# A change to a kernel

A Trainium2 kernel in raw Bass. Each change is traced through the code before it is run; then its result is given, and at the end why.

## The inputs

From the reference program:

~~~python
kernel_name = 'mk_adaln_ffn_d1_seqx_r8_1f7107'
~~~

The reference program's inputs, by name, type and shape:

~~~text
x: float32 [32, 32, 256]
itok_B_1_198: int32 [32]
L0_cond_weights: float32 [200, 32, 32]
L0_ffn_gate_w: float32 [256, 8]
L0_ffn_w1: float32 [8, 256, 1024]
L0_ffn_b1: float32 [8, 1024]
L0_ffn_w2: float32 [8, 1024, 256]
L0_ffn_b2: float32 [8, 256]
L0_ffn_wd: float32 [8, 256, 32]
L0_ffn_wu: float32 [8, 32, 256]
L0_ffn_sw1: float32 [256, 1024]
L0_ffn_sb1: float32 [1024]
L0_ffn_sw2: float32 [1024, 256]
L0_ffn_sb2: float32 [256]
L0_ffn_swd: float32 [256, 32]
L0_ffn_swu: float32 [32, 256]
~~~

## The kernel

This version passes the check below. Parts that the changes do not touch are left out, as marked.

~~~python
from contextlib import ExitStack
import concourse.bass as bass
from concourse import mybir
F32 = mybir.dt.float32
F32R = mybir.dt.float32r
BF16 = mybir.dt.bfloat16
I32 = mybir.dt.int32
U32 = mybir.dt.uint32
ALU = mybir.AluOpType
ACT = mybir.ActivationFunctionType
AX_X = mybir.AxisListType.X
P = 128
B, C, D = 32, 32, 256
T = B * C
NT = T // P
SPT = P // C
E, K = 8, 2
H = 4 * D
RANK = 32
CAP = int(T * 1.25 / E)
SLOTS = K * CAP
SHARED_SCALE = 0.2
KD = D // P
NF = H // P
HT = NF + 1
HALF = T // 2
HTILES = HALF // P
ROW = D + 4
VALUES = 3
ST = (SLOTS + P - 1) // P
ST_ROWS = [min(P, SLOTS - s * P) for s in range(ST)]
CHUNKS = 4
LATE_LO = 1
FC = H // CHUNKS
FT = NF // CHUNKS
FEW = 2 * P + P // 4
STEP = P // 8
COUNT_AT = 4
ROWS_FROM = E // 2
STEPS_AT = (2, 4)
SIZES = [FEW - STEP * sum(r >= s for s in STEPS_AT) for r in range(E)]
WARM_UP = 7
ACT_DIAG = 1
PAST_END = float(1 << 20)
N_BIAS1, N_SBIAS1 = E * NF, NF
N_BIAS = N_BIAS1 + N_SBIAS1
LOW = 3 * RANK
LOW_GATE = LOW + 2 * E
def build(nc, x, itok, cond_w, gate_w, w1, b1, w2, b2, wd, wu, sw1, sb1, sw2, sb2, swd, swu, out, slot_rows, cond_rows):
    with ExitStack() as ctx:
        def sb(name, shape, dt=F32):
            return ctx.enter_context(nc.sbuf_tensor(name, shape, dt))
        def bank(name):
            return ctx.enter_context(nc.psum_tensor(name, [P, 512], F32))
        def sem(name):
            return ctx.enter_context(nc.semaphore(name))
        hid_ps = [bank(f"hid_ps{i}") for i in range(3)]
        y_ps = [bank(f"y_ps{i}") for i in range(2)]
        turn_ps = [bank(f"turn_ps{i}") for i in range(2)]
        row_ps = bank("row_ps")
        ident = sb("ident", [P, P])
        before = sb("before", [P, P], BF16)
# ... lines 63 to 83 left out
        logits = sb("logits", [P, NT, E])
        expd = sb("expd", [P, NT, E])
# ... lines 86 to 105 left out
        slot_src = sb("slot_src", [P, E, ST], I32)
        gate_raw = sb("gate_raw", [P, KD, E])
        bias_rows = sb("bias_rows", [P, P])
        bias_t = sb("bias_t", [P, N_BIAS])
        less_high = sb("less_high", [P, 1])
        empty_row = sb("empty_row", [P, D])
        x_in = sb("x_in", [P, NT, D])
        cond_g = sb("cond_g", [B, C * C])
        cond_diag = sb("cond_diag", [P, NT, P])
        token_row = sb("token_row", [P, NT, D])
        base = sb("base", [P, NT, D])
        xct_h = sb("xct_h", [P, KD, T], F32R)
        xct_l = sb("xct_l", [P, KD, T], F32R)
# ... lines 119 to 130 left out
        w2_raw = sb("w2_raw", [P, NF, D])
# ... lines 132 to 134 left out
        wd_h = [sb(f"wd_h{i}", [P, KD, 3, RANK], F32R) for i in range(2)]
        wd_l = [sb(f"wd_l{i}", [P, KD, 3, RANK], F32R) for i in range(2)]
        w2_h = [sb(f"w2_h{i}", [P, NF, D], F32R) for i in range(2)]
        w2_l = [sb(f"w2_l{i}", [P, NF, D], F32R) for i in range(2)]
        wu_s = [sb(f"wu_s{i}", [P, D], F32R) for i in range(2)]
        gelu_f = sb("gelu_f", [P, 3, HALF])
        scores = gelu_f[0:2 * E, :, :].rearrange("p r n -> p (r n)")[:, 0:T]
        cond_t = gelu_f[0:C, :, :].rearrange("p r n -> p (r n)")[:, 0:C * B]
        hid_h = sb("hid_h", [P, NF, HALF], F32R)
        hid_l = sb("hid_l", [P, NF, HALF], F32R)
        low_s = sb("low_s", [P, HALF], F32R)
        itok_in = sem("itok_in")
        x_loaded = [sem(f"x_loaded{h}") for h in range(2)]
# ... lines 148 to 151 left out
        w2_in = sem("w2_in")
# ... lines 153 to 164 left out
        cond_turned = sem("cond_turned")
        diag_dve = sem("diag_dve")
        diag_act = sem("diag_act")
        xct_made = sem("xct_made")
        xct_hi = sem("xct_hi")
        xct_lo = sem("xct_lo")
        rows_made = sem("rows_made")
        rows_copied = sem("rows_copied")
        rows_zero = sem("rows_zero")
        low_ready = sem("low_ready")
        gate_hi = sem("gate_hi")
        gate_lo = sem("gate_lo")
        logits_made = sem("logits_made")
        scores_copied = sem("scores_copied")
        bias_turned = sem("bias_turned")
        bias_ready = sem("bias_ready")
        route = sem("route")
        centred = sem("centred")
        expd_made = sem("expd_made")
        chosen_made = sem("chosen_made")
# ... lines 185 to 200 left out
        w2_hi = sem("w2_hi")
        w2_lo = sem("w2_lo")
# ... lines 203 to 205 left out
        hid_gelu = sem("hid_gelu")
# ... lines 207 to 228 left out
        wd_v = wd.rearrange("e (k p) r -> e p k r", p=P)
        def hid_count(u, j):
            return u * HT + (j + 1)
        def hid_before(v):
            return v * HT
        def wd_pair(v, par):
            if v > 0:
                return wd_h[par][:, :, :, :], wd_l[par][:, :, :, :]
            return [w[:, :, 0:LOW].rearrange("p k (g r) -> p k g r", g=3) for w in (low_gate_h, low_gate_l)]
        def made_count(u, j):
            if u == 1 and j == 0:
                return 2
            return hid_count(u, j) + (1 if u == 0 and j > 0 else 0)
        def hid_ring(u):
            return hid_ps + [row_ps, y_ps[1]] if u == 0 else hid_ps
        def hid_bank(u, j):
            return turn_ps[1] if u == 1 and j == 0 else hid_ring(u)[j % len(hid_ring(u))]
        rows_bank = [y_ps[0], y_ps[1], row_ps]
        rows_tiles = [ST - 1] + list(range(ST - 1))
        TURNED_AT = 2
        def y_before(v):
            return 2 * HTILES + sum(KD if e < ROWS_FROM else ST for e in range(v - 2))
        block = ctx.enter_context(nc.Block())
        @block.sync
        def _(sp):
            at_rank = {}
            def load_first(v):
                if v == 1:
                    sp.wait_ge(order_known, 1)
                at_rank[v] = sp.value_load(order[0:1, v - 1:v], min_val=0, max_val=E - 1)
                e = at_rank[v]
                sp.wait_ge(w1_lo, v * CHUNKS)
                sp.dma_start(w1_raw[:, :, :], w1_v[e]).then_inc(w1_in, 16)
                sp.wait_ge(wd_lo, v)
                sp.dma_start(wd_raw[:, :, :], wd_v[e]).then_inc(wd_in, 16)
                sp.wait_ge(wu_lo, v)
                for g in range(3):
                    sp.dma_start(wu_raw[g * RANK:(g + 1) * RANK, :], wu[e]).then_inc(wu_in, 16)
                sp.dma_start(wu_raw[LOW:LOW + 2, :], b2[e].partition_broadcast(2)).then_inc(wu_in, 16)
            def load_second(v):
                sp.wait_ge(w2_lo, v * CHUNKS)
                sp.dma_start(w2_raw[:, :, :], w2_v[at_rank[v]]).then_inc(w2_in, 16)
            sp.dma_start(itok_col[:, :], itok.rearrange("(b a) -> b a", a=1)).then_inc(itok_in, 16)
            sp.dma_start(x_in[:, 0:HTILES, :], x_v[:, 0:HTILES, :]).then_inc(x_loaded[0], 16)
            sp.dma_start(gate_raw[:, :, :], gate_w.rearrange("(k p) e -> p k e", p=P)).then_inc(gate_in, 16)
            sp.dma_start(wd_raw[:, :, :], swd.rearrange("(k p) r -> p k r", p=P)).then_inc(wd_in, 16)
            sp.wait_ge(cond_in, 16)
            sp.dma_start(x_in[:, HTILES:NT, :], x_v[:, HTILES:NT, :]).then_inc(x_loaded[1], 16)
            sp.dma_start(w1_raw[:, :, H // 2:H], sw1_v[:, :, H // 2:H]).then_inc(w1b_in, 16)
            sp.dma_start(w2_raw[:, :, :], sw2.rearrange("(t p) f -> p t f", p=P)).then_inc(w2_in, 16)
            for g in range(3):
                sp.dma_start(wu_raw[g * RANK:(g + 1) * RANK, :], swu).then_inc(wu_in, 16)
            sp.wait_ge(rows_zero, 1)
            sp.dma_start(wu_raw[LOW:LOW + 2, :], sb2.partition_broadcast(2)).then_inc(wu_in, 16)
            for h in range(2):
                sp.wait_ge(rows_copied, (h + 1) * NT // 4)
                half = slice(h * HTILES, (h + 1) * HTILES)
                sp.dma_start(x_rows_v[:, half, :], token_row[:, half, :]).then_inc(x_rows_out[h], 16)
            load_first(1)
            load_second(1)
            sp.wait_ge(empty_made, 1)
            sp.dma_start(spare_v, empty_row[0:64, :].unsqueeze(1).to_broadcast([64, SLOTS // 64, D])).then_inc(spare_out, 16)
            for h in range(2):
                sp.wait_ge(base_done, (h + 1) * HTILES)
                sp.dma_start(out_v[:, h * HTILES:(h + 1) * HTILES, :],
                             base[:, h * HTILES:(h + 1) * HTILES, :]).then_inc(base_out, 16)
                if h == 0:
                    load_first(2)
                    load_second(2)
            for e in range(2, E):
                load_first(e + 1)
                load_second(e + 1)
            sp.wait_ge(spare_out, 16)
            sp.wait_ge(base_out, 32)
            sp.wait_ge(combined, 16 * ST * E)
        @block.gpsimd
        def _(pool):
# ... lines 306 to 334 left out
            def wd_hi_part(v, par):
                if v >= 2:
                    pool.wait_ge(hid_made, hid_before(v))
                pool.wait_ge(wd_in, 16 * (v + 1))
                pool.tensor_copy(wd_pair(v, par)[0], wd_raw[:, :, :].unsqueeze(2).to_broadcast(
                    [P, KD, 3, RANK])).then_inc(wd_hi, 1)
            def wu_hi_part(v, par):
                if v >= 2:
                    pool.wait_ge(y_made, y_before(v))
                pool.wait_ge(wu_in, 64 * (v + 1))
                pool.tensor_copy(wu_s[par][:, :], wu_raw[:, :]).then_inc(wu_hi, 1)
            def gather(e, par):
                if e >= 2:
                    pool.wait_ge(slots_turned, (e - 1) * KD)
                for s in range(ST):
                    n = ST_ROWS[s]
                    pool.indirect_dma_start(
                        out=slot_in[par][0:n, s, :], out_offset=None, in_=x_rows,
                        in_offset=bass.IndirectOffsetOnAxis(ap=slot_src[0:n, e, s:s + 1].bitcast(U32),
                                                            axis=0)).then_inc(slots_in[par], 16)
            def combine(e, par):
                pool.wait_ge(y_weighted, e * ST + 1)
                if e > 0:
                    pool.wait_ge(combined, e * (16 * ST))
                for i, s in enumerate(rows_tiles if e >= ROWS_FROM else range(ST)):
                    n = ST_ROWS[s]
                    if i > 0:
                        pool.wait_ge(y_weighted, e * ST + i + 1)
                    pool.indirect_dma_start(
                        out=out, out_offset=bass.IndirectOffsetOnAxis(ap=slot_tok[0:n, e, s:s + 1].bitcast(U32), axis=0),
                        in_=y_row[0:n, s, :], in_offset=None,
                        compute_op=ALU.add).then_inc(combined, 16)
            wd_hi_part(0, 0)
            wu_hi_part(0, 0)
            ranks = [0]
            def rank(ins):
                ranks[0] += 1
                ins.then_inc(ranking, 1)
                pool.wait_ge(ranking, ranks[0])
            def rank_experts():
# ... lines 375 to 409 left out
            def period(e, par, split=True):
                if split and e + 2 < E:
                    gather(e + 2, par)
                if split:
                    wd_hi_part(e + 2, par)
                    wu_hi_part(e + 2, par)
                if e == 1:
                    pool.wait_ge(base_out, 32)
                    pool.wait_ge(spare_out, 16)
                if e > 0:
                    combine(e - 1, 1 - par)
# ... lines 421 to 425 left out
        def _(act):
            act.dma_start(w1_raw[:, :, 0:H // 2], sw1_v[:, :, 0:H // 2]).then_inc(w1_in, 16)
            act.dma_start(bias_rows[0:N_BIAS1, :], b1.rearrange("e (t p) -> (e t) p", p=P)).then_inc(biases_in, 16)
            act.dma_start(bias_rows[N_BIAS1:N_BIAS1 + N_SBIAS1, :],
                          sb1.rearrange("(t p) -> t p", p=P)).then_inc(biases_in, 16)
            def w1_chunk(v, par, c):
                if c == 0:
                    act.wait_ge(w1_in, 16 * (v + 1))
                act.activation(w1_h[par][:, :, c * FC:(c + 1) * FC], w1_raw[:, :, c * FC:(c + 1) * FC],
                               ACT.Copy).then_inc(w1_hi, 1)
            def w2_chunk(v, par, c):
                if c == 0:
                    act.wait_ge(w2_in, 16 * (v + 1))
                    if v >= 2:
                        act.wait_ge(y_made, y_before(v))
                act.activation(w2_h[par][:, c * FT:(c + 1) * FT, :], w2_raw[:, c * FT:(c + 1) * FT, :],
                               ACT.Copy).then_inc(w2_hi, 1)
            act.wait_ge(gate_in, 16)
            act.activation(low_gate_h[:, :, LOW:LOW + E], gate_raw[:, :, :], ACT.Copy).then_inc(gate_hi, 1)
            for c in range(CHUNKS // 2):
                w1_chunk(0, 0, c)
            act.wait_ge(diag_zero, 1)
            act.wait_ge(cond_turned, 1)
            for g in range(SPT - ACT_DIAG, SPT):
                rows = slice(g * C, (g + 1) * C)
                act.activation(cond_diag[rows, :, rows], diag_v[:, g, :, :], ACT.Copy).then_inc(diag_act, 1)
            act.wait_ge(bias_turned, 1)
            act.activation(bias_t[:, :], row_ps[:, 0:N_BIAS], ACT.Copy).then_inc(bias_ready, 1)
            def xct_hi_half(h):
                for k in range(KD):
                    act.wait_ge(xct_made, h * KD + k + 1)
                    src = hid_ps[k] if h == 0 else turn_ps[k]
                    act.activation(xct_h[:, k, h * HALF:(h + 1) * HALF], src[:, :], ACT.Copy).then_inc(xct_hi, 1)
            row_banks = [y_ps[0], y_ps[1], row_ps, hid_ps[2]]
            def copy_rows(b):
                act.wait_ge(rows_made, b + 1)
                act.activation(token_row[:, 2 * b:2 * b + 2, :],
                               row_banks[b][:, :].rearrange("p (t f) -> p t f", t=2), ACT.Copy).then_inc(rows_copied, 1)
            xct_hi_half(0)
            act.wait_ge(w1b_in, 16)
            w1_chunk(0, 0, CHUNKS // 2)
            xct_hi_half(1)
            w1_chunk(0, 0, CHUNKS // 2 + 1)
            copy_rows(0)
            w2_chunk(0, 0, 0)
            copy_rows(1)
            w2_chunk(0, 0, 1)
            copy_rows(2)
            copy_rows(3)
            for c in range(CHUNKS // 2, CHUNKS):
                w2_chunk(0, 0, c)
            act.wait_ge(centred, 1)
            act.activation(expd[:, :, :], logits[:, :, :], ACT.Exp).then_inc(expd_made, 1)
            def gelu_tile(u, j, n, bias):
                act.wait_ge(hid_made, made_count(u, j))
                if u == 1 and j == 0:
                    act.wait_ge(y_made, HTILES)
                if u == 0 and j < 3:
                    pass
                else:
                    act.wait_ge(hid_split, hid_count(u, j) - 3)
                src = hid_bank(u, j)
                if j == 0:
                    act.activation(gelu_f[2 * RANK:3 * RANK, 0, 0:n], src[2 * RANK:3 * RANK, 0:n], ACT.Gelu)
                    act.activation(low_s[0:LOW, 0:n], src[0:LOW, 0:n], ACT.Gelu).then_inc(hid_gelu, 1)
                else:
                    act.activation(gelu_f[:, j % 3, 0:n], src[:, 0:n], ACT.Gelu, bias=bias(j - 1))
                    act.activation(hid_h[:, j - 1, 0:n], src[:, 0:n], ACT.Gelu, bias=bias(j - 1)).then_inc(hid_gelu, 1)
            def slots_hi_part():
                for k in range(KD):
                    act.activation(xs_h[:, k, :], turn_ps[k][:, 0:SLOTS], ACT.Copy).then_inc(slots_hi, 1)
            shared_bias = lambda f: bias_t[:, N_BIAS1 + f:N_BIAS1 + f + 1]
            for j in range(HT):
                gelu_tile(0, j, HALF, shared_bias)
                if j == COUNT_AT:
                    act.wait_ge(pos_made, 1)
                    act.activation(used_raw[:, :, :], turn_ps[0][:, NT * K * E:(NT + 1) * K * E].rearrange(
                        "p (k e) -> p k e", k=K), ACT.Copy).then_inc(used_copied, 1)
            for j in range(HT):
                gelu_tile(1, j, HALF, shared_bias)
                if j % 2 == 1:
                    w1_chunk(1, 1, j // 2)
            for c in range(CHUNKS):
                w2_chunk(1, 1, c)
            act.wait_ge(slots_turned, KD)
            slots_hi_part()
            act.wait_ge(bias_sorted, 1)
            def period(e, par, split=True):
                for j in range(HT):
                    gelu_tile(e + 2, j, SLOTS, lambda f: bias_s[:, e, f:f + 1])
                if split:
                    for c in range(CHUNKS):
                        w1_chunk(e + 2, par, c)
                        if c == 1:
                            act.wait_ge(slots_turned, e * KD + 2 * KD)
                            slots_hi_part()
                    for c in range(CHUNKS):
                        w2_chunk(e + 2, par, c)
                for m in range(KD if e < ROWS_FROM else 0):
                    act.wait_ge(y_made, 2 * HTILES + (e * KD + (m + 1)))
                    act.activation(y_t[:, m, :], y_ps[m][:, 0:SLOTS], ACT.Copy).then_inc(y_copied, 1)
            period(0, 0)
            for e in range(1, E - 1):
                period(e, e % 2)
            period(7, 1, split=False)
        @block.vector
        def _(dve):
            dve.memset(wu_raw[LOW:P, :], 0.0).then_inc(rows_zero, 1)
            dve.memset(cond_diag[:, :, :], 0.0).then_inc(diag_zero, 1)
            dve.memset(less_high[:, :], 0.0)
            dve.memset(low_s[LOW:P, :].bitcast(F32), 0.0).then_inc(low_ready, 1)
            dve.wait_ge(low_ready, 1)
            dve.memset(less_high[RANK:2 * RANK, :], -1.0)
            dve.memset(less_high[LOW:LOW + 1, :], -1.0)
# ... lines 540 to 543 left out
            dve.tensor_tensor(low_gate_h[:, :, LOW + E:LOW_GATE], gate_raw[:, :, :],
                              low_gate_h[:, :, LOW:LOW + E].bitcast(F32), ALU.subtract).then_inc(gate_lo, 1)
            def w1_chunk(c, par, v):
                dve.wait_ge(w1_hi, v * CHUNKS + c + 1)
                cols = slice(c * FC, (c + 1) * FC)
                dve.tensor_tensor(w1_l[par][:, :, cols], w1_raw[:, :, cols], w1_h[par][:, :, cols].bitcast(F32),
                                  ALU.subtract).then_inc(w1_lo, 1)
            def w2_chunk(c, par, v):
                dve.wait_ge(w2_hi, v * CHUNKS + c + 1)
                rows = slice(c * FT, (c + 1) * FT)
                dve.tensor_tensor(w2_l[par][:, rows, :], w2_raw[:, rows, :], w2_h[par][:, rows, :].bitcast(F32),
                                  ALU.subtract).then_inc(w2_lo, 1)
            def wd_part(par, v):
                dve.wait_ge(wd_hi, v + 1)
                hi, lo = wd_pair(v, par)
                dve.tensor_tensor(lo, wd_raw[:, :, :].unsqueeze(2).to_broadcast([P, KD, 3, RANK]), hi.bitcast(F32),
                                  ALU.subtract).then_inc(wd_lo, 1)
            def wu_part(par, v):
                dve.wait_ge(wu_hi, v + 1)
                dve.wait_ge(low_ready, 2)
                dve.scalar_tensor_tensor(out=wu_s[par][:, :], in0=wu_s[par][:, :].bitcast(F32), scalar=less_high[:, 0:1],
                                         in1=wu_raw[:, :], op0=ALU.mult, op1=ALU.add).then_inc(wu_lo, 1)
            def split_tile(u, j, n):
                dve.wait_ge(hid_gelu, hid_count(u, j))
                if j == 0:
                    lo = slice(2 * RANK, 3 * RANK)
                    dve.tensor_tensor(low_s[lo, 0:n], gelu_f[lo, 0, 0:n], low_s[lo, 0:n].bitcast(F32),
                                      ALU.subtract).then_inc(hid_split, 1)
                else:
                    dve.tensor_tensor(hid_l[:, j - 1, 0:n], gelu_f[:, j % 3, 0:n], hid_h[:, j - 1, 0:n].bitcast(F32),
                                      ALU.subtract).then_inc(hid_split, 1)
# ... lines 575 to 583 left out
            def xct_lo_half(h):
                for k in range(KD):
                    dve.wait_ge(xct_hi, h * KD + k + 1)
                    src = hid_ps[k] if h == 0 else turn_ps[k]
                    cols = slice(h * HALF, (h + 1) * HALF)
                    dve.tensor_tensor(xct_l[:, k, cols], src[:, :], xct_h[:, k, cols].bitcast(F32),
                                      ALU.subtract).then_inc(xct_lo, 1)
            def copy_scores(h):
                dve.wait_ge(hid_made, made_count(h, 0))
                dve.tensor_copy(scores[:, h * HALF:(h + 1) * HALF], hid_bank(h, 0)[LOW:LOW_GATE, :]).then_inc(scores_copied, 1)
            xct_lo_half(0)
            w1_chunk(CHUNKS // 2, 0, 0)
            xct_lo_half(1)
            copy_scores(0)
            w1_chunk(CHUNKS // 2 + 1, 0, 0)
            copy_scores(1)
            for c in range(CHUNKS // 2):
                w2_chunk(c, 0, 0)
            steps = [0]
            def step(ins):
                steps[0] += 1
                ins.then_inc(route, 1)
                dve.wait_ge(route, steps[0])
            def over_e(ap):
                return ap.unsqueeze(2).to_broadcast([P, NT, E])
# ... lines 609 to 611 left out
            step(dve.tensor_reduce(top[:, :], logits[:, :, :], AX_X, ALU.max))
            dve.tensor_tensor(logits[:, :, :], logits[:, :, :], over_e(top[:, :]), ALU.subtract).then_inc(centred, 1)
            def choose(k):
                if k == 0:
                    dve.wait_ge(expd_made, 1)
                    step(dve.tensor_reduce(denom[:, :], expd[:, :, :], AX_X, ALU.add))
                    step(dve.reciprocal(denom[:, :], denom[:, :]))
                    dve.wait_ge(consts, 11)
                else:
                    step(dve.scalar_tensor_tensor(out=expd[:, :, :], in0=chosen[:, :, 0, :], scalar=-4.0,
                                                  in1=expd[:, :, :], op0=ALU.mult, op1=ALU.add))
                step(dve.tensor_reduce(top[:, :], expd[:, :, :], AX_X, ALU.max))
                step(dve.tensor_tensor(is_top[:, :, :], expd[:, :, :], over_e(top[:, :]), ALU.is_equal))
                step(dve.tensor_tensor(is_top[:, :, :], is_top[:, :, :], rank_of[:, :, :], ALU.mult))
                step(dve.tensor_reduce(best[:, :], is_top[:, :, :], AX_X, ALU.max))
                step(dve.tensor_tensor(chosen[:, :, k, :], rank_of[:, :, :], over_e(best[:, :]), ALU.is_equal))
                step(dve.tensor_tensor(weight[:, :, k], top[:, :], denom[:, :], ALU.mult))
            def make_values():
                dve.engine_nop().then_inc(chosen_made, 1)
                step(dve.tensor_copy(values[:, :, :, 1].bitcast(F32R), weight[:, :, :]))
                step(dve.tensor_tensor(values[:, :, :, 2], weight[:, :, :], values[:, :, :, 1], ALU.subtract))
            def place_tokens():
                dve.wait_ge(pos_made, 1)
                step(dve.tensor_scalar(used[:, :, :], turn_ps[0][:, NT * K * E:(NT + 1) * K * E].rearrange(
                    "p (k e) -> p k e", k=K), float(CAP), None, ALU.min))
                step(dve.tensor_tensor(is_top[:, :, :], used[:, 0:1, :].to_broadcast([P, NT, E]),
                                       chosen[:, :, 1, :], ALU.mult))
                step(dve.tensor_reduce(best[:, :], is_top[:, :, :], AX_X, ALU.add))
                step(dve.tensor_tensor(picked[:, :, :, :],
                                       turn_ps[0][:, 0:NT * K * E].rearrange("p (t k e) -> p t k e", t=NT, k=K),
                                       chosen[:, :, :, :], ALU.mult))
                step(dve.tensor_reduce(pos[:, :, :], picked[:, :, :, :], AX_X, ALU.add))
                step(dve.tensor_scalar(slot_f[:, :, :], pos[:, :, :], float(CAP), PAST_END, ALU.is_ge, ALU.mult))
                step(dve.tensor_tensor(pos[:, :, 1], pos[:, :, 1], best[:, :], ALU.add))
                step(dve.tensor_tensor(slot_of[:, :, :], pos[:, :, :], slot_f[:, :, :], ALU.add))
                step(dve.tensor_scalar(tile_past[:, :, :], slot_of[:, :, :], float(P), None, ALU.is_ge))
                step(dve.scalar_tensor_tensor(out=tile_of[:, :, :], in0=slot_of[:, :, :], scalar=float(2 * P),
                                              in1=tile_past[:, :, :], op0=ALU.is_ge, op1=ALU.add))
                dve.scalar_tensor_tensor(out=place_of[:, :, :], in0=tile_of[:, :, :], scalar=-float(P),
                                         in1=slot_of[:, :, :], op0=ALU.mult, op1=ALU.add).then_inc(places_known, 1)
# ... lines 652 to 664 left out
            def value_tokens():
                for k in range(K):
                    dve.tensor_tensor(key_values[k],
                                      keyed[:, :, k, :, :].rearrange("p t e s -> p t (e s)").unsqueeze(2).to_broadcast(
                                          [P, NT, VALUES, E * ST]),
                                      values[:, :, k, :].unsqueeze(3).to_broadcast([P, NT, VALUES, E * ST]),
                                      ALU.mult).then_inc(keyed_made, 1)
                step(dve.tensor_tensor(used_by[:, :], used[:, 0, :], used[:, 1, :], ALU.add))
                for i in range(len(STEPS_AT)):
                    step(dve.tensor_tensor(used_by[:, :], used_by[:, :], steps_down[:, i, :], ALU.add))
                dve.tensor_reduce(most_used[:, :], used_by[:, :], AX_X, ALU.max).then_inc(used_known, 1)
            def sort_biases():
                picks = y_t[:, :, :].rearrange("p k n -> p (k n)")[:, 0:E * NF * E].rearrange("p (r f e) -> p r f e", r=E, f=NF)
                dve.tensor_tensor(picks, bias_t[:, 0:N_BIAS1].rearrange("p (e f) -> p f e", e=E).unsqueeze(1).to_broadcast(
                    [P, E, NF, E]), has_rank[:, :, :].unsqueeze(2).to_broadcast([P, E, NF, E]), ALU.mult).then_inc(bias_picked, 1)
                dve.wait_ge(bias_picked, 1)
                dve.tensor_reduce(bias_s[:, :, :], picks, AX_X, ALU.add).then_inc(bias_sorted, 1)
            def side_data():
                dve.wait_ge(map_made, 1)
                turned = turn_ps[1][:, 0:VALUES * E * ST].rearrange("p (v e s) -> p v e s", v=VALUES, e=E)
                token = turned[:, 0, :, :]
                dve.tensor_scalar(slot_src[:, :, :], token, -1.0, 0.0, ALU.add, ALU.max)
                dve.tensor_scalar(slot_free[:, :, :], token, 0.0, None, ALU.is_equal).then_inc(side_math, 1)
                dve.tensor_copy(slot_w[:, :, :], turned[:, 1, :, :]).then_inc(side_math, 1)
                dve.wait_ge(side_math, 2)
                dve.tensor_tensor(slot_row[:, :, :], slot_free[:, :, :], spare_row[:, :, :], ALU.mult).then_inc(side_math, 1)
                dve.tensor_tensor(slot_w[:, :, :], slot_w[:, :, :], turned[:, 2, :, :], ALU.add)
                dve.wait_ge(side_math, 3)
                dve.scalar_tensor_tensor(out=slot_tok[:, :, :], in0=token, scalar=-1.0, in1=slot_row[:, :, :],
                                         op0=ALU.add, op1=ALU.add).then_inc(slots_sided, 1)
            def shared_row(t):
                dve.wait_ge(y_made, t + 1)
                dve.scalar_tensor_tensor(out=base[:, t, :], in0=y_ps[t % 2][:, 0:D], scalar=SHARED_SCALE,
                                         in1=x_in[:, t, :], op0=ALU.mult, op1=ALU.add).then_inc(base_done, 1)
            def slots_lo_part(e):
                for k in range(KD):
                    dve.wait_ge(slots_hi, e * KD + (k + 1))
                    dve.tensor_tensor(xs_l[:, k, :], turn_ps[k][:, 0:SLOTS], xs_h[:, k, :].bitcast(F32),
                                      ALU.subtract).then_inc(slots_lo, 1)
            def weigh_rows(e, par):
                if e > 0:
                    dve.wait_ge(combined, e * (16 * ST))
                dve.wait_ge(slots_sided, 1)
                for s in range(ST):
                    n = ST_ROWS[s]
                    dve.wait_ge(y_turned, e * ST + (1 if s == 0 else ST))
                    src = y_ps[0][0:n, 0:D] if s == 0 else row_ps[0:n, (s - 1) * D:s * D]
                    dve.tensor_scalar(y_row[0:n, s, :], src, slot_w[0:n, e, s:s + 1], None,
                                      ALU.mult).then_inc(y_weighted, 1)
            def weigh_made(e):
                dve.wait_ge(combined, e * (16 * ST))
                dve.wait_ge(slots_sided, 1)
                for i, s in enumerate(rows_tiles):
                    n = ST_ROWS[s]
                    dve.wait_ge(y_made, y_before(e + 2) + (i + 1))
                    dve.tensor_scalar(y_row[0:n, s, :], rows_bank[s][0:n, 0:D], slot_w[0:n, e, s:s + 1], None,
                                      ALU.mult).then_inc(y_weighted, 1)
            choose(0)
            choose(1)
            make_values()
            for j in range(HT):
                split_tile(0, j, HALF)
                if j == 0:
                    wu_part(0, 0)
                if j == 2 or j == 3:
                    w2_chunk(CHUNKS // 2 + j - 2, 0, 0)
            place_tokens()
            for t in range(HTILES):
                shared_row(t)
                if t == 0:
                    key_tokens()
                if t == 1:
                    value_tokens()
            for j in range(HT):
                split_tile(1, j, HALF)
                if j % 2 == 1:
                    w1_chunk(j // 2, 1, 1)
                if j == 5:
                    side_data()
                if j == 6:
                    wd_part(1, 1)
                    wu_part(1, 1)
            for t in range(HTILES, NT):
                shared_row(t)
                if t == HTILES:
                    w2_chunk(0, 1, 1)
# ... lines 751 to 756 left out
            w2_chunk(3, 1, 1)
            def period(e, par, rows=True, split=True):
                if e == E - 1:
                    weigh_made(e - 1)
                for j in range(HT):
                    split_tile(e + 2, j, SLOTS)
                    if rows and j == 3 and e < E - 1:
                        if e - 1 < ROWS_FROM:
                            weigh_rows(e - 1, 1 - par)
                        else:
                            weigh_made(e - 1)
                    if rows and 2 <= j < LATE_LO + 2 and e < E - 1:
                        w2_chunk(CHUNKS - LATE_LO - 2 + j, 1 - par, e + 1)
                    if e == E - 1 and 1 <= j <= CHUNKS:
                        w2_chunk(j - 1, 1 - par, e + 1)
                if split:
                    for c in range(CHUNKS):
                        w1_chunk(c, par, e + 2)
                        if c == 1:
                            wd_part(par, e + 2)
                            wu_part(par, e + 2)
                            slots_lo_part(e + 1)
                    for c in range(CHUNKS - LATE_LO if e + 2 < E else 0):
                        w2_chunk(c, par, e + 2)
# ... lines 781 to 786 left out
        def _(pe):
            def three(out_ap, l_h, l_l, r_h, r_l, start, stop):
                pe.matmul(out_ap, l_h, r_h, start=start, stop=False)
                pe.matmul(out_ap, l_h, r_l, start=False, stop=False)
                return pe.matmul(out_ap, l_l, r_h, start=False, stop=stop)
# ... lines 792 to 796 left out
            pe.wait_ge(biases_in, 32)
            pe.transpose(row_ps[:, 0:N_BIAS], bias_rows[0:N_BIAS, :], ident[0:N_BIAS, 0:N_BIAS]).then_inc(bias_turned, 1)
            for h in range(2):
                pe.wait_ge(diag_dve, SPT - ACT_DIAG)
                pe.wait_ge(diag_act, ACT_DIAG)
                pe.wait_ge(x_loaded[h], 16)
                for k in range(KD):
                    dst = hid_ps[k] if h == 0 else turn_ps[k]
                    for t in range(HTILES):
                        ins = pe.matmul(dst[:, t * P:(t + 1) * P], x_in[:, h * HTILES + t, k * P:(k + 1) * P],
                                        cond_diag[:, h * HTILES + t, :], start=True, stop=True)
                    ins.then_inc(xct_made, 1)
            def make_rows(b):
                for t in (2 * b, 2 * b + 1):
                    ins = pe.matmul(row_banks[b][:, (t % 2) * D:(t % 2 + 1) * D], cond_diag[:, t, :], x_in[:, t, :],
                                    start=True, stop=True)
                ins.then_inc(rows_made, 1)
            def gate_tokens():
                pe.wait_ge(scores_copied, 2)
                for t in range(NT):
                    ins = pe.transpose(turn_ps[0][:, t * 2 * E:(t + 1) * 2 * E], scores[:, t * P:(t + 1) * P],
                                       ident[0:2 * E, 0:2 * E])
                ins.then_inc(logits_made, 1)
            pe.wait_ge(bias_ready, 1)
            row_banks = [y_ps[0], y_ps[1], row_ps, hid_ps[2]]
            def count_before():
                pe.wait_ge(chosen_made, 1)
                flat = chosen[:, :, :, :].rearrange("p t k e -> p (t k e)")
                w = K * E
                for s in range(NT, 0, -1):
                    pe.matmul(turn_ps[0][:, s * w:(NT + 1) * w], ones[:, :], flat[:, 0:(NT + 1 - s) * w],
                              start=(s == NT), stop=False, skip_group_check=True)
                ins = pe.matmul(turn_ps[0][:, 0:NT * w], before[:, :], flat, start=False, stop=True,
                                skip_group_check=True)
                ins.then_inc(pos_made, 1)
            def hidden(u, j, par, v, x_h, x_l, cols, n):
                if j > 0 and (j - 1) % FT == 0:
                    pe.wait_ge(w1_lo, v * CHUNKS + ((j - 1) // FT + 1))
                if j == 0:
                    pe.wait_ge(wd_lo, v + 1)
                if u < 2 and j == 0:
                    pe.wait_ge(gate_lo, 1)
                    pe.wait_ge(xct_lo, (u + 1) * KD)
                elif u > 0 or j >= len(hid_ring(0)):
                    pe.wait_ge(hid_gelu, hid_count(u, j) - len(hid_ring(u)))
                m = P if j > 0 else LOW if u > 1 else LOW_GATE
                dst = hid_bank(u, j)[0:m, 0:n]
                for k in range(KD):
                    if j == 0 and u < 2:
                        l_h, l_l = low_gate_h[:, k, :], low_gate_l[:, k, :]
                    elif j == 0:
                        l_h, l_l = (w[:, k, :, :].rearrange("p g r -> p (g r)") for w in (wd_h[par], wd_l[par]))
                    else:
                        l_h, l_l = (w[:, k, (j - 1) * P:j * P] for w in (w1_h[par], w1_l[par]))
                    ins = three(dst, l_h, l_l, x_h[:, k, cols], x_l[:, k, cols], k == 0, k == KD - 1)
                ins.then_inc(hid_made, 1)
            def shared_out(h, t):
                n = h * HTILES + t
                if t == 0:
                    pe.wait_ge(w2_lo, CHUNKS)
                    pe.wait_ge(wu_lo, 1)
                    pe.wait_ge(hid_split, h * HT + 1)
                if n >= 2:
                    pe.wait_ge(base_done, n - 1)
                else:
                    pe.wait_ge(rows_copied, NT // 2)
                dst = y_ps[n % 2][:, 0:D]
                cols = slice(t * P, (t + 1) * P)
                pe.matmul(dst, low_s[:, cols], wu_s[0][:, :], start=True, stop=False)
                for f in range(NF):
                    if t == 0:
                        pe.wait_ge(hid_split, h * HT + (f + 2))
                    ins = three(dst, hid_h[:, f, cols], hid_l[:, f, cols], w2_h[0][:, f, :], w2_l[0][:, f, :],
                                False, f == NF - 1)
                ins.then_inc(y_made, 1)
            def expert_out(e, m, par, size):
                v = e + 1
                if m == 0:
                    pe.wait_ge(w2_lo, v * CHUNKS + CHUNKS)
                    pe.wait_ge(wu_lo, v + 1)
                    if e == 0:
                        pe.wait_ge(base_done, 2 * HTILES)
                    else:
                        pe.wait_ge(y_weighted, e * ST)
# ... lines 881 to 911 left out
            def turn_slots(e, par, tiles):
                pe.wait_ge(slots_in[par], (e // 2 + 1) * 16 * ST)
                if e == 0:
                    pe.wait_ge(consts, 11)
                    pe.wait_ge(slots_sided, 1)
                else:
                    pe.wait_ge(slots_lo, e * KD)
                for k in range(KD):
                    for s in range(tiles):
                        ins = pe.transpose(turn_ps[k][:, s * P:(s + 1) * P], slot_in[par][:, s, k * P:(k + 1) * P],
                                           ident[:, :])
                    ins.then_inc(slots_turned, 1)
            def turn_results(e):
# ... lines 925 to 927 left out
                for m in range(KD):
                    if m > 0:
                        pe.wait_ge(y_copied, e * KD + (m + 1))
                    for s in range(ST):
# ... lines 932 to 935 left out
                        if m == KD - 1:
                            ins.then_inc(y_turned, 1)
            def map_slots():
                pe.wait_ge(keyed_made, K)
                for k in range(K):
                    for t in range(NT):
                        pe.wait_ge(at_place_made, k * NT + t + 1)
                        ins = pe.matmul(turn_ps[1][:, 0:VALUES * E * ST], at_place[:, t, k, :],
                                        key_values[k][:, t, :, :].rearrange("p v g -> p (v g)"),
                                        start=(k == 0 and t == 0), stop=(k == K - 1 and t == NT - 1))
                ins.then_inc(map_made, 1)
            half_cols = [slice(h * HALF, (h + 1) * HALF) for h in range(2)]
            hidden(0, 0, 0, 0, xct_h, xct_l, half_cols[0], HALF)
            make_rows(0)
            hidden(1, 0, 0, 0, xct_h, xct_l, half_cols[1], HALF)
            make_rows(1)
            gate_tokens()
            make_rows(2)
            make_rows(3)
            for h in range(2):
                cols = half_cols[h]
                for j in range(1, HT):
                    if h == 0 and j == 2:
                        pe.wait_ge(rows_copied, NT // 2)
                    hidden(h, j, 0, 0, xct_h, xct_l, cols, HALF)
                    if h == 0 and j == COUNT_AT:
                        count_before()
                    if h == 1 and j == 5:
                        map_slots()
                for t in range(HTILES):
                    shared_out(h, t)
                    if h == 1 and t == 1:
                        turn_slots(0, 0, ST)
            def experts(sizes):
                for e, size in enumerate(sizes):
                    other = (e + 1) % 2
# ... lines 972 to 989 left out
_INS = ["x", "itok_B_1_198", "L0_cond_weights", "L0_ffn_gate_w", "L0_ffn_w1", "L0_ffn_b1", "L0_ffn_w2", "L0_ffn_b2",
        "L0_ffn_wd", "L0_ffn_wu", "L0_ffn_sw1", "L0_ffn_sb1", "L0_ffn_sw2", "L0_ffn_sb2", "L0_ffn_swd", "L0_ffn_swu"]
def kernel(**inputs):
# ... lines 993 to 997 left out
    for name in _INS:
        a = np.ascontiguousarray(inputs[name])
        arrays[f"in_{name}"] = a
        args.append(nc.dram_tensor(f"in_{name}", a.shape, mybir.dt.from_np(a.dtype), kind="ExternalInput").ap())
    out = nc.dram_tensor("out_rows", (T + SLOTS, D), F32, kind="ExternalOutput").ap()
    slot_rows = nc.dram_tensor("slot_rows", (E * SLOTS, ROW), F32, kind="Internal").ap()
    cond_rows = nc.dram_tensor("cond_rows", (B, C * C), F32, kind="Internal").ap()
# ... lines 1005 to 1008 left out
~~~

## The check

Each version is built for the chip and then run in the instruction-level simulator with its race detector on. The run must end, and the outputs must be finite and agree with the reference within bounds. A version can fail by a data race, a semaphore race, a deadlock, NaN or inf, wrong values, a read of memory that it has not written, or a refusal by the build. The simulator fills memory that was never written with NaN and refuses most reads of bytes that still belong to an earlier tile.

## Change 1, to the kernel above

~~~diff
--- before.py
+++ after.py
@@ -35,7 +35,9 @@
 FT = NF // CHUNKS
 FEW = 2 * P + P // 4
 STEP = P // 8
-COUNT_AT = 4
+COUNT_AT = 7
+EXP_AT = 2
+MAP_AT = 6
 ROWS_FROM = E // 2
 STEPS_AT = (2, 4)
 SIZES = [FEW - STEP * sum(r >= s for s in STEPS_AT) for r in range(E)]
@@ -109,6 +111,7 @@
         bias_t = sb("bias_t", [P, N_BIAS])
         less_high = sb("less_high", [P, 1])
         empty_row = sb("empty_row", [P, D])
+        warm_act = sb("warm_act", [P, 1])
         x_in = sb("x_in", [P, NT, D])
         cond_g = sb("cond_g", [B, C * C])
         cond_diag = sb("cond_diag", [P, NT, P])
@@ -138,7 +141,8 @@
         w2_l = [sb(f"w2_l{i}", [P, NF, D], F32R) for i in range(2)]
         wu_s = [sb(f"wu_s{i}", [P, D], F32R) for i in range(2)]
         gelu_f = sb("gelu_f", [P, 3, HALF])
-        scores = gelu_f[0:2 * E, :, :].rearrange("p r n -> p (r n)")[:, 0:T]
+        scores = token_row[0:2 * E, :, :].rearrange("p t f -> p (t f)")[:, 0:T]
+        xct_f = base[:, :, :].rearrange("p t f -> p (t f)").rearrange("p (k n) -> p k n", k=KD)
         cond_t = gelu_f[0:C, :, :].rearrange("p r n -> p (r n)")[:, 0:C * B]
         hid_h = sb("hid_h", [P, NF, HALF], F32R)
         hid_l = sb("hid_l", [P, NF, HALF], F32R)
@@ -168,9 +172,11 @@
         xct_made = sem("xct_made")
         xct_hi = sem("xct_hi")
         xct_lo = sem("xct_lo")
+        xct_summed = sem("xct_summed")
         rows_made = sem("rows_made")
         rows_copied = sem("rows_copied")
         rows_zero = sem("rows_zero")
+        warm_set = sem("warm_set")
         low_ready = sem("low_ready")
         gate_hi = sem("gate_hi")
         gate_lo = sem("gate_lo")
@@ -240,9 +246,10 @@
                 return 2
             return hid_count(u, j) + (1 if u == 0 and j > 0 else 0)
         def hid_ring(u):
-            return hid_ps + [row_ps, y_ps[1]] if u == 0 else hid_ps
+            return hid_ps + [row_ps, y_ps[1], y_ps[0]] if u == 0 else hid_ps
         def hid_bank(u, j):
             return turn_ps[1] if u == 1 and j == 0 else hid_ring(u)[j % len(hid_ring(u))]
+        token_bank = [row_ps] + hid_ps
         rows_bank = [y_ps[0], y_ps[1], row_ps]
         rows_tiles = [ST - 1] + list(range(ST - 1))
         TURNED_AT = 2
@@ -365,6 +372,16 @@
                         in_=y_row[0:n, s, :], in_offset=None,
                         compute_op=ALU.add).then_inc(combined, 16)
             wd_hi_part(0, 0)
+            for h in range(2):
+                cols = slice(h * HALF, (h + 1) * HALF)
+                for k in range(KD):
+                    pool.wait_ge(xct_lo, h * KD + k + 1)
+                    pool.tensor_tensor(xct_f[:, k, cols], xct_h[:, k, cols].bitcast(F32), xct_l[:, k, cols].bitcast(F32),
+                                       ALU.add).then_inc(xct_summed, 1)
+            pool.wait_ge(w2_in, 16)
+            for c in range(CHUNKS):
+                pool.tensor_copy(w2_h[0][:, c * FT:(c + 1) * FT, :],
+                                 w2_raw[:, c * FT:(c + 1) * FT, :]).then_inc(w2_hi, 1)
             wu_hi_part(0, 0)
             ranks = [0]
             def rank(ins):
@@ -440,6 +457,8 @@
                         act.wait_ge(y_made, y_before(v))
                 act.activation(w2_h[par][:, c * FT:(c + 1) * FT, :], w2_raw[:, c * FT:(c + 1) * FT, :],
                                ACT.Copy).then_inc(w2_hi, 1)
+            act.wait_ge(warm_set, 1)
+            act.activation(warm_act[:, :], warm_act[:, :], ACT.Gelu)
             act.wait_ge(gate_in, 16)
             act.activation(low_gate_h[:, :, LOW:LOW + E], gate_raw[:, :, :], ACT.Copy).then_inc(gate_hi, 1)
             for c in range(CHUNKS // 2):
@@ -456,26 +475,15 @@
                     act.wait_ge(xct_made, h * KD + k + 1)
                     src = hid_ps[k] if h == 0 else turn_ps[k]
                     act.activation(xct_h[:, k, h * HALF:(h + 1) * HALF], src[:, :], ACT.Copy).then_inc(xct_hi, 1)
-            row_banks = [y_ps[0], y_ps[1], row_ps, hid_ps[2]]
             def copy_rows(b):
                 act.wait_ge(rows_made, b + 1)
                 act.activation(token_row[:, 2 * b:2 * b + 2, :],
-                               row_banks[b][:, :].rearrange("p (t f) -> p t f", t=2), ACT.Copy).then_inc(rows_copied, 1)
+                               token_bank[b][:, :].rearrange("p (t f) -> p t f", t=2), ACT.Copy).then_inc(rows_copied, 1)
             xct_hi_half(0)
             act.wait_ge(w1b_in, 16)
             w1_chunk(0, 0, CHUNKS // 2)
             xct_hi_half(1)
             w1_chunk(0, 0, CHUNKS // 2 + 1)
-            copy_rows(0)
-            w2_chunk(0, 0, 0)
-            copy_rows(1)
-            w2_chunk(0, 0, 1)
-            copy_rows(2)
-            copy_rows(3)
-            for c in range(CHUNKS // 2, CHUNKS):
-                w2_chunk(0, 0, c)
-            act.wait_ge(centred, 1)
-            act.activation(expd[:, :, :], logits[:, :, :], ACT.Exp).then_inc(expd_made, 1)
             def gelu_tile(u, j, n, bias):
                 act.wait_ge(hid_made, made_count(u, j))
                 if u == 1 and j == 0:
@@ -497,14 +505,19 @@
             shared_bias = lambda f: bias_t[:, N_BIAS1 + f:N_BIAS1 + f + 1]
             for j in range(HT):
                 gelu_tile(0, j, HALF, shared_bias)
+                if j == EXP_AT:
+                    act.wait_ge(centred, 1)
+                    act.activation(expd[:, :, :], logits[:, :, :], ACT.Exp).then_inc(expd_made, 1)
                 if j == COUNT_AT:
                     act.wait_ge(pos_made, 1)
                     act.activation(used_raw[:, :, :], turn_ps[0][:, NT * K * E:(NT + 1) * K * E].rearrange(
                         "p (k e) -> p k e", k=K), ACT.Copy).then_inc(used_copied, 1)
+            for b in range(NT // 2):
+                copy_rows(b)
             for j in range(HT):
                 gelu_tile(1, j, HALF, shared_bias)
-                if j % 2 == 1:
-                    w1_chunk(1, 1, j // 2)
+                if j >= HT - CHUNKS:
+                    w1_chunk(1, 1, j - (HT - CHUNKS))
             for c in range(CHUNKS):
                 w2_chunk(1, 1, c)
             act.wait_ge(slots_turned, KD)
@@ -530,6 +543,7 @@
             period(7, 1, split=False)
         @block.vector
         def _(dve):
+            dve.memset(warm_act[:, :], 0.0).then_inc(warm_set, 1)
             dve.memset(wu_raw[LOW:P, :], 0.0).then_inc(rows_zero, 1)
             dve.memset(cond_diag[:, :, :], 0.0).then_inc(diag_zero, 1)
             dve.memset(less_high[:, :], 0.0)
@@ -597,8 +611,8 @@
             copy_scores(0)
             w1_chunk(CHUNKS // 2 + 1, 0, 0)
             copy_scores(1)
-            for c in range(CHUNKS // 2):
-                w2_chunk(c, 0, 0)
+            split_tile(0, 0, HALF)
+            split_tile(0, 1, HALF)
             steps = [0]
             def step(ins):
                 steps[0] += 1
@@ -627,7 +641,6 @@
                 step(dve.tensor_tensor(chosen[:, :, k, :], rank_of[:, :, :], over_e(best[:, :]), ALU.is_equal))
                 step(dve.tensor_tensor(weight[:, :, k], top[:, :], denom[:, :], ALU.mult))
             def make_values():
-                dve.engine_nop().then_inc(chosen_made, 1)
                 step(dve.tensor_copy(values[:, :, :, 1].bitcast(F32R), weight[:, :, :]))
                 step(dve.tensor_tensor(values[:, :, :, 2], weight[:, :, :], values[:, :, :, 1], ALU.subtract))
             def place_tokens():
@@ -719,15 +732,18 @@
                     dve.wait_ge(y_made, y_before(e + 2) + (i + 1))
                     dve.tensor_scalar(y_row[0:n, s, :], rows_bank[s][0:n, 0:D], slot_w[0:n, e, s:s + 1], None,
                                       ALU.mult).then_inc(y_weighted, 1)
+            split_tile(0, 2, HALF)
             choose(0)
+            split_tile(0, 3, HALF)
             choose(1)
+            dve.engine_nop().then_inc(chosen_made, 1)
+            split_tile(0, 4, HALF)
             make_values()
-            for j in range(HT):
+            wu_part(0, 0)
+            for j in range(5, HT):
                 split_tile(0, j, HALF)
-                if j == 0:
-                    wu_part(0, 0)
-                if j == 2 or j == 3:
-                    w2_chunk(CHUNKS // 2 + j - 2, 0, 0)
+            for c in range(CHUNKS):
+                w2_chunk(c, 0, 0)
             place_tokens()
             for t in range(HTILES):
                 shared_row(t)
@@ -737,11 +753,11 @@
                     value_tokens()
             for j in range(HT):
                 split_tile(1, j, HALF)
-                if j % 2 == 1:
-                    w1_chunk(j // 2, 1, 1)
-                if j == 5:
+                if j >= HT - CHUNKS:
+                    w1_chunk(j - (HT - CHUNKS), 1, 1)
+                if j == MAP_AT:
                     side_data()
-                if j == 6:
+                if j == MAP_AT + 1:
                     wd_part(1, 1)
                     wu_part(1, 1)
             for t in range(HTILES, NT):
@@ -807,9 +823,13 @@
                                         cond_diag[:, h * HTILES + t, :], start=True, stop=True)
                     ins.then_inc(xct_made, 1)
             def make_rows(b):
+                pe.wait_ge(xct_summed, KD * (b * 2 // HTILES + 1))
+                last = HT - NT // 2 + b
+                pe.wait_ge(hid_gelu, hid_count(0, 3 if b == 0 else last))
                 for t in (2 * b, 2 * b + 1):
-                    ins = pe.matmul(row_banks[b][:, (t % 2) * D:(t % 2 + 1) * D], cond_diag[:, t, :], x_in[:, t, :],
-                                    start=True, stop=True)
+                    for k in range(KD):
+                        ins = pe.transpose(token_bank[b][:, (t % 2) * D + k * P:(t % 2) * D + (k + 1) * P],
+                                           xct_f[:, k, t * P:(t + 1) * P], ident[:, :])
                 ins.then_inc(rows_made, 1)
             def gate_tokens():
                 pe.wait_ge(scores_copied, 2)
@@ -818,7 +838,6 @@
                                        ident[0:2 * E, 0:2 * E])
                 ins.then_inc(logits_made, 1)
             pe.wait_ge(bias_ready, 1)
-            row_banks = [y_ps[0], y_ps[1], row_ps, hid_ps[2]]
             def count_before():
                 pe.wait_ge(chosen_made, 1)
                 flat = chosen[:, :, :, :].rearrange("p t k e -> p (t k e)")
@@ -853,17 +872,16 @@
             def shared_out(h, t):
                 n = h * HTILES + t
                 if t == 0:
-                    pe.wait_ge(w2_lo, CHUNKS)
                     pe.wait_ge(wu_lo, 1)
                     pe.wait_ge(hid_split, h * HT + 1)
                 if n >= 2:
                     pe.wait_ge(base_done, n - 1)
-                else:
-                    pe.wait_ge(rows_copied, NT // 2)
                 dst = y_ps[n % 2][:, 0:D]
                 cols = slice(t * P, (t + 1) * P)
                 pe.matmul(dst, low_s[:, cols], wu_s[0][:, :], start=True, stop=False)
                 for f in range(NF):
+                    if n == 0 and f % FT == 0:
+                        pe.wait_ge(w2_lo, f // FT + 1)
                     if t == 0:
                         pe.wait_ge(hid_split, h * HT + (f + 2))
                     ins = three(dst, hid_h[:, f, cols], hid_l[:, f, cols], w2_h[0][:, f, :], w2_l[0][:, f, :],
@@ -946,22 +964,22 @@
                 ins.then_inc(map_made, 1)
             half_cols = [slice(h * HALF, (h + 1) * HALF) for h in range(2)]
             hidden(0, 0, 0, 0, xct_h, xct_l, half_cols[0], HALF)
-            make_rows(0)
             hidden(1, 0, 0, 0, xct_h, xct_l, half_cols[1], HALF)
-            make_rows(1)
-            gate_tokens()
-            make_rows(2)
-            make_rows(3)
             for h in range(2):
                 cols = half_cols[h]
                 for j in range(1, HT):
-                    if h == 0 and j == 2:
+                    if h == 1 and j == 1:
                         pe.wait_ge(rows_copied, NT // 2)
                     hidden(h, j, 0, 0, xct_h, xct_l, cols, HALF)
+                    if h == 0 and j == 1:
+                        gate_tokens()
                     if h == 0 and j == COUNT_AT:
                         count_before()
-                    if h == 1 and j == 5:
+                    if h == 1 and j == MAP_AT:
                         map_slots()
+                if h == 0:
+                    for b in range(NT // 2):
+                        make_rows(b)
                 for t in range(HTILES):
                     shared_out(h, t)
                     if h == 1 and t == 1:
~~~

### Trace

1. The diff in order.
- COUNT_AT becomes 7; EXP_AT=2 and MAP_AT=6 are added.
- `warm_act` [P,1] and semaphores `warm_set`, `xct_summed` are new.
- `scores` moves from `gelu_f` to `token_row`; `xct_f` is a view of `base`.
- `hid_ring(0)` gains `y_ps[0]`; `token_bank` = row_ps, hid_ps0..2.
- Pool gains four xct sums and the v=0 `w2_h[0]` copies with `w2_hi`.
- ACT gains a Gelu warm-up, loses its v=0 w2 chunks, moves Exp after gelu(0,2) and `copy_rows` after gelu(0,8). w1_chunk(1) moves to j=5..8.
- DVE interleaves splits with `choose`, moves `chosen_made`, `wu_part`, the w2 chunks and `side_data`.
- PE builds rows by transposing `xct_f`, after h=0 hidden tiles; `gate_tokens` comes after hidden(0,1); `shared_out` loses two waits and gets per-chunk `w2_lo` waits.

2. Constants. T=1024, NT=8, HTILES=4, NF=8, HT=9, FT=2, KD=2, HALF=512. `base` holds 8·256=2048 fp32 per partition and `xct_f` needs 2·1024=2048, so the view fits. `scores` needs 1024 of `token_row`'s 2048. SBUF growth is one column.

3. Warm-up. `dve.memset(warm_act[:, :], 0.0).then_inc(warm_set, 1)` precedes ACT's `wait_ge(warm_set, 1)`. The operand is initialised and nothing reads the result.

4. Does anything overwrite `scores` early? DVE writes it, PE waits `scores_copied` 2 and reads. ACT's `copy_rows` waits `rows_made`, whose producer follows `gate_tokens` on PE; matmuls complete in program order. All of `token_row` is then rewritten before SP sends it on `rows_copied` 2 and 4.

5. `xct_f` in `base`. Pool waits `xct_lo` 1..4, each implying `xct_hi`, then sums. make_rows thresholds are KD*(2b//4+1): 2, 2, 4, 4, matching tiles 0-3 (first half) and 4-7 (second). The first `base` write, `shared_row(0)`, waits `y_made` 1, which PE raises after all transposes. Both write-after-write and write-after-read are closed.
Pool's operands are SBUF only. Values: xct = x_in.T @ cond_diag, so its transpose is cond_diag.T @ x_in, the old row. Columns (t%2)*256+k*128 cover 0..511. The high plus low sum is nearly fp32-exact. `ident` is already used by PE for the bias transpose. A transpose clears bits, not other columns' data.

6. Six-bank ring. u=0: j=0 hid0, 1 hid1, 2 hid2, 3 row_ps, 4 y1, 5 y0, 6 hid0, 7 hid1, 8 hid2. hidden(0,6) waits `hid_gelu` 1, (0,7) waits 2, (0,8) waits 3, each the former reader. DVE's `copy_scores(0)` on hid0 is complete too, because `gate_tokens` precedes. row_ps at j=3 had the bias read, covered by `bias_ready`. Earlier diagonal building is covered by `diag_dve` and `diag_act`.

7. make_rows banks. b=0 waits hid_gelu 4 (j=3, row_ps); b=1 waits 7 (j=6, hid0); b=2 waits 8 (hid1); b=3 waits 9 (hid2). Exact matches. hidden(1,1) then waits `rows_copied` 4 before hid1 is overwritten, and later tiles follow on PE.
Removing the `rows_copied` wait in shared_out: y0 and y1 now hold j=5 and j=4, and make_rows(3) already waited `hid_gelu` 9.

8. Bank clash at gelu(0,0)? It used to follow `centred`, hence the scores copy. Now ACT and DVE can read hid_ps[0] together. ACT reads partitions 64:96 and 0:96, quadrants 0-2; DVE reads `[LOW:LOW_GATE]` = 96:112, quadrant 3. The Trainium skill's PSUM page states that different quadrants of one bank may be accessed at the same time. No conflict. gelu(1,0) on turn_ps[1] waits `y_made` 4, far behind copy_scores(1).

9. `gelu_f` without the Exp barrier. gelu(0,1) writes slot 1 early, and `cond_t` lies in partitions 0:32 of slots 0-1. Part of its users is left out, but ACT's gelu waits `hid_made`, PE's matmuls waited for the finished diagonals, and `scores` no longer lives there. gelu(0,3) onward waits hid_split 1, 2, and so on, the usual ring of three.

10. Liveness, first half. PE gives (0,0), (1,0), (0,1): counts 1, 2, 3, equal to made_count(0,1)=3. DVE does copy_scores(1) then split 0 and 1; gelu 0 and 1 need no split. PE turns logits; DVE raises `centred`; ACT after gelu 2 runs Exp. DVE split 2, choose(0), split 3 (gelu 3 needs split count 1), choose(1), `chosen_made`, split 4.
ACT: gelu 5, 6, 7 need 3, 4, 5 splits, all available without `pos_made`. PE reaches count_before after hidden(0,7), gets `chosen_made`, and raises `pos_made`; ACT copies `used_raw`, gelu 8 needs split 5. DVE reaches split 5 after wu_part, which waits Pool's `wu_hi`. Pool needs only xct_lo 4, w2_in 16 and wu_in 64, none depending on later DVE work. No cycle.

11. Is `chosen_made` on an engine_nop safe? The last steps of choose(1) wait on `route` after writing `chosen`, so the data has landed. turn_ps[0] overwrite by the count follows the logits read for the same reason. The ACT read for `used_raw` precedes gelu 8, which PE awaits.

12. `w2_hi` has two producers. Can ACT's v=1 increment satisfy a v=0 wait? ACT needs w2_in 32; SP issues that load after w2_lo 4, which needs w2_hi 4 from Pool. Ordered, and `w2_raw` is free by then. PE reads `w2_h[0]` through Pool → w2_hi → DVE → w2_lo. At n=0, f=0,2,4,6 waits 1..4; later rows follow on the same queue.

13. Second half. ACT's copy_rows needs rows_made, which needs only gelu(0,8) and Pool's sums. gelu(1,0) waits y_made 4; DVE supplies base_done. The w1 reload requires `order_known`, whose producer is partly hidden, but its input `used_copied` is already raised. w1 chunks pair at j=5..8 on ACT and DVE, each ACT chunk after a gelu needing no later split: gelu(1,8) needs 15, split(1,5).
map_slots after hidden(1,6) overwrites turn_ps[1]; hidden(1,6) waited hid_gelu 13, above gelu(1,0)'s 10. DVE's side_data follows split(1,6), with keying done earlier. hidden(1,3) waits 10, (1,4) waits 11: correct for a ring of three.

14. Same-engine DVE neighbours: `wu_part` reads long-finished memsets and `wu_s` behind `wu_hi`; the subtract raising `centred` is read by DVE only after `expd_made`. key_tokens, rank_experts and lines 306-334 are left out, so aliases there cannot be checked.

15. Weighing. Every removed wait has a replacement on a printed chain, and bank thresholds match the ring exactly. The riskiest new access is DVE's write of `base` over `xct_f`, closed by `dve.wait_ge(y_made, t + 1)` behind PE's transposes. The simultaneous reads of hid_ps[0] are closed by quadrants. The forecast is a pass, with residual risk in unprinted lines.

Verdict before the run: it passes the check (chance of passing: 86 in 100).

### Result

The version passed the check. It also gave the right result on a Trainium2 chip.

## Why change 1 passed

A near version read memory that it had not written, or went out of bounds:

~~~text
RuntimeError: Attempt to read data for sbuf tensor warm_act (id: 57) accessed memory that's uninitialized
~~~

From that version to this one:

~~~diff
--- before.py
+++ after.py
@@ -177,4 +177,5 @@
         rows_copied = sem("rows_copied")
         rows_zero = sem("rows_zero")
+        warm_set = sem("warm_set")
         low_ready = sem("low_ready")
         gate_hi = sem("gate_hi")
@@ -457,4 +458,5 @@
                 act.activation(w2_h[par][:, c * FT:(c + 1) * FT, :], w2_raw[:, c * FT:(c + 1) * FT, :],
                                ACT.Copy).then_inc(w2_hi, 1)
+            act.wait_ge(warm_set, 1)
             act.activation(warm_act[:, :], warm_act[:, :], ACT.Gelu)
             act.wait_ge(gate_in, 16)
@@ -542,4 +544,5 @@
         @block.vector
         def _(dve):
+            dve.memset(warm_act[:, :], 0.0).then_inc(warm_set, 1)
             dve.memset(wu_raw[LOW:P, :], 0.0).then_inc(rows_zero, 1)
             dve.memset(cond_diag[:, :, :], 0.0).then_inc(diag_zero, 1)
~~~

The easiest place to break is the Gelu warm-up. ACT runs `act.activation(warm_act[:, :], warm_act[:, :], ACT.Gelu)`, which reads a fresh SBUF tensor that no DMA fills. The only writer before it is `dve.memset(warm_act[:, :], 0.0).then_inc(warm_set, 1)` on DVE, and `act.wait_ge(warm_set, 1)` puts the read after it. The near version lacks the semaphore, the wait and the memset. Its message names `warm_act` as uninitialized, which fits those lines exactly. That a result is discarded does not excuse the read: as the message shows, the check refuses this activation's read of memory never written.

The memset with no wait was not run. Likely it would be a race, since the code's engines are ordered only by semaphores.

Another new risk is `xct_f`, a view of `base`. Pool sums into it after `pool.wait_ge(xct_lo, h * KD + k + 1)`. PE transposes it after `xct_summed` reaches 2, 2, 4, 4 for b = 0 to 3. The first printed write of `base` as a result sits behind `dve.wait_ge(y_made, t + 1)`, and PE raises `y_made` only after all four `make_rows` calls. The Trainium skill's PSUM page states that matmuls complete in program order.

The trace in hindsight. Step 3 decided the near version's point: memset, increment and wait all stand before the activation. Steps 5 and 7 close the reuse of `base` and the row banks.

Step 10, "Pool needs only xct_lo 4, w2_in 16 and wu_in 64": Pool also waits `wd_in` 16 in `wd_hi_part(0, 0)`; no cycle follows. Step 14, "the subtract raising centred is read by DVE only after expd_made": in the printed lines ACT's Exp reads `logits`, and DVE then reads `expd`.

Step 6 on the earlier diagonal building, step 13 on `order_known` and on keying, and the lists in step 14 rested on left-out lines. The pass settles these doubts for the simulator, and the correct chip run agrees.

To carry over. When a change adds a dummy activation to warm an engine, check that its operand is written first and that a semaphore orders the write before the read, even when nothing uses the result.
